# A change to a kernel

A Trainium2 kernel in Tile for eight cores. Each change is traced through the code before it is run; then its result is given, and at the end why.

## The inputs

From the reference program:

~~~python
kernel_name = 'mk_seq_postln_d1_jaxref_r4_da0119'
~~~

The reference program's inputs, by name, type and shape, before any split over the cores:

~~~text
L0_attn_x: bfloat16 [8, 512, 256]
L0_attn_sf_w: bfloat16 [256, 256]
L0_attn_sf_b: bfloat16 [256]
L0_attn_mask: bfloat16 [256, 256]
L0_attn_wq: bfloat16 [256, 256]
L0_attn_bq: bfloat16 [256]
L0_attn_wk: bfloat16 [256, 256]
L0_attn_bk: bfloat16 [256]
L0_attn_wv: bfloat16 [256, 256]
L0_attn_bv: bfloat16 [256]
L0_attn_wo: bfloat16 [256, 256]
L0_attn_bo: bfloat16 [256]
L0_attn_ff1_w: bfloat16 [1024, 256]
L0_attn_ff1_b: bfloat16 [1024]
L0_attn_ff2_w: bfloat16 [256, 1024]
L0_attn_ff2_b: bfloat16 [256]
L0_attn_g1: bfloat16 [256]
L0_attn_b1: bfloat16 [256]
L0_attn_g2: bfloat16 [256]
L0_attn_b2: bfloat16 [256]
L0_attn_g3: bfloat16 [256]
L0_attn_b3: bfloat16 [256]
L0_ffn_centroids: bfloat16 [8, 256]
L0_ffn_ln_g: bfloat16 [8, 256]
L0_ffn_ln_b: bfloat16 [8, 256]
L0_ffn_w1: bfloat16 [8, 1024, 256]
L0_ffn_b1: bfloat16 [8, 1024]
L0_ffn_w2: bfloat16 [8, 256, 1024]
L0_ffn_b2: bfloat16 [8, 256]
~~~

## The kernel

This version passes the check below.

~~~python
import numpy as np
import concourse.bass as bass
from concourse import mybir
from concourse.libnrt import PhysicalAddress, get_dma_mask_from_physical, logical_to_physical_core_id
F32 = mybir.dt.float32
BF = mybir.dt.bfloat16
F16 = mybir.dt.float16
ALU = mybir.AluOpType
ACTF = mybir.ActivationFunctionType
AX = mybir.AxisListType
ALL = ("core_a", "core_b", "hbm")
GROUPS = [list(range(8))]
CAP = 128
SP = 256
def input_shard_spec():
    return {
        "L0_attn_x": (ALL, None, None),
        "L0_attn_ff1_w": (ALL, None),
        "L0_attn_ff2_w": (None, ALL),
        "L0_ffn_w1": (ALL, None, None),
        "L0_ffn_w2": (ALL, None, None),
        "L0_ffn_ln_g": (ALL, None),
        "L0_ffn_ln_b": (ALL, None),
        "L0_ffn_b1": (ALL, None),
    }
def kernel(tc, ins, outs):
    nc = tc.nc
    I = {k.replace("L0_attn_", "").replace("L0_ffn_", "e_"): v[:] for k, v in ins.items()}
    out = outs[0]
    with (
        tc.sbuf_pool(name="keep", bufs=1) as kp,
        tc.sbuf_pool(name="work", bufs=2) as wk,
        tc.psum_pool(name="ps", bufs=1) as ps,
        tc.manual_schedule(engines={mybir.EngineType.PE, mybir.EngineType.DVE, mybir.EngineType.Activation}),
    ):
        ring = [list(range(8)), 0]
        def set_ring(ids):
            ring[0], ring[1] = ids, 0
        def bank(shape, dt, name):
            b = ring[0][ring[1] % len(ring[0])]
            ring[1] += 1
            return ps.tile(shape, dt, name=name, tag="b%d" % b)
        xb = kp.tile([128, 4, 256], BF, name="xb")
        xsrc = I["x"][0].rearrange("(t p) f -> p t f", p=128)
        def load_nat(name, eng):
            t = kp.tile([128, 2, 256], BF, name="n_" + name)
            eng.dma_start(out=t[:], in_=I[name].rearrange("(o p) i -> p o i", p=128))
            return t
        def load_vecs(tile_, names, eng):
            r0 = 0
            for n in names:
                src = I[n]
                src = src.rearrange("(r f) -> r f", f=128) if len(src.shape) == 1 else src.rearrange("e (r f) -> (e r) f", f=128)
                k = src.shape[0]
                eng.dma_start(out=tile_[r0:r0 + k, :], in_=src)
                r0 += k
        ident = kp.tile([128, 128], BF, name="ident")
        nc.gpsimd.memset(ident[:], 0.0)
        nc.gpsimd.affine_select(out=ident[:], in_=ident[:], pattern=[[-1, 128]], compare_op=ALU.not_equal,
                                fill=1.0, base=0, channel_multiplier=1)
        vr0 = kp.tile([4, 128], BF, name="vr0")
        load_vecs(vr0, ["g1", "b1"], nc.scalar)
        nc.sync.dma_start(out=xb[:, 0:2], in_=xsrc[:, 0:2])
        nc.sync.dma_start(out=xb[:, 2:4], in_=xsrc[:, 2:4])
        tc.keep_in_program_order(nc.scalar.preload_act_table(ACTF.Sqrt))
        sfw_n = load_nat("sf_w", nc.sync)
        msk_n = load_nat("mask", nc.sync)
        rowb = kp.tile([1, 4, 256], BF, name="rowb")
        nc.sync.dma_start(out=rowb[:, 0, :], in_=I["sf_b"].unsqueeze(0))
        wq_n = load_nat("wq", nc.sync)
        wk_n = load_nat("wk", nc.sync)
        wv_n = load_nat("wv", nc.sync)
        eps_t = kp.tile([128, 1], F32, name="eps_t")
        nc.gpsimd.memset(eps_t[:], 1e-5)
        ones1 = kp.tile([1, 128], BF, name="ones1")
        nc.gpsimd.memset(ones1[:], 1.0)
        vrA = kp.tile([8, 128], BF, name="vrA")
        load_vecs(vrA, ["g2", "b2", "bq", "bk"], nc.gpsimd)
        ARR = np.zeros((128, 16), np.float32)
        p = np.arange(128)
        ARR[:, 0] = ((p // 16) % 2 == 0)
        ARR[:, 1] = ((p // 16) % 2 == 1)
        for e in range(8):
            ARR[:, 2 + e] = e * SP + p
        cst_d = nc.inline_tensor(ARR)
        cst = kp.tile([128, 16], F32, name="cst")
        nc.gpsimd.dma_start(out=cst[:], in_=cst_d[:])
        vrB = kp.tile([24, 128], BF, name="vrB")
        load_vecs(vrB, ["e_ln_g", "e_ln_b", "e_b1", "g3", "b3", "ff1_b"], nc.gpsimd)
        w1_n = kp.tile([128, 8, 256], BF, name="w1_n", tag="A")
        nc.sync.dma_start(out=w1_n[:], in_=I["e_w1"][0].rearrange("(c p) d -> p c d", p=128))
        w2_n = kp.tile([128, 2, 1024], BF, name="w2_n", tag="B")
        nc.sync.dma_start(out=w2_n[:], in_=I["e_w2"][0].rearrange("(o p) f -> p o f", p=128))
        ff1_n = kp.tile([128, 256], BF, name="ff1_n")
        nc.sync.dma_start(out=ff1_n[:], in_=I["ff1_w"])
        ff2_n = kp.tile([128, 2, 128], BF, name="ff2_n")
        nc.sync.dma_start(out=ff2_n[:], in_=I["ff2_w"].rearrange("(o p) i -> p o i", p=128))
        nc.sync.dma_start(out=rowb[:, 1, :], in_=I["bv"].unsqueeze(0))
        wo_n = load_nat("wo", nc.sync)
        nc.sync.dma_start(out=rowb[:, 2, :], in_=I["bo"].unsqueeze(0))
        nc.sync.dma_start(out=rowb[:, 3, :], in_=I["ff2_b"].unsqueeze(0))
        cen_n = kp.tile([8, 256], BF, name="cen_n")
        nc.sync.dma_start(out=cen_n[:], in_=I["e_centroids"])
        eb2 = kp.tile([8, 256], BF, name="eb2")
        nc.sync.dma_start(out=eb2[:], in_=I["e_b2"])
        caus = kp.tile([128, 128], BF, name="caus")
        nc.gpsimd.memset(caus[:], 1.0)
        nc.gpsimd.affine_select(out=caus[:], in_=caus[:], pattern=[[1, 128]], compare_op=ALU.is_ge,
                                fill=0.0, base=0, channel_multiplier=-1)
        va = kp.tile([128, 4, 16, 17], BF, name="va")
        nc.gpsimd.memset(va[:, :, :, 16:17], 1.0)
        act_copy, dve_copy = nc.scalar.copy, nc.vector.tensor_copy
        def warm(n):
            if n:
                junk = bank([128, 4, 128], F32, "junk")
                for _ in range(n):
                    nc.tensor.matmul(junk[:], lhsT=ident[:], rhs=ident[:].unsqueeze(1).broadcast_to([128, 4, 128]),
                                     start=True, stop=True)
        def ln_stats(src_of, name):
            mv = wk.tile([128, 2, 2], F32, name="mv_" + name, bufs=2)
            sts = []
            for i in range(2):
                st = wk.tile([128, 6], F32, name="st", bufs=4)
                nc.vector.bn_stats(out=st[:], in_=src_of(i))
                sts.append(st)
            for i in range(2):
                nc.vector.bn_aggr(out=mv[:, i, :], in_=sts[i][:])
            return mv
        def ln_sd(mv, name):
            sd = wk.tile([128, 2], F32, name="sd_" + name, bufs=2)
            nc.scalar.activation(out=sd[:], in_=mv[:, :, 1], func=ACTF.Sqrt, bias=eps_t[:], scale=1.0)
            return sd
        def ln_apply(src_of, mv, sd, name):
            rs = wk.tile([128, 2], F32, name="rs_" + name, bufs=2)
            nc.vector.reciprocal(out=rs[:], in_=sd[:])
            xhs = []
            for i in range(2):
                xh = wk.tile([128, 256], BF, name="xh", bufs=4)
                nc.vector.tensor_scalar(out=xh[:], in0=src_of(i), scalar1=mv[:, i, 0:1], scalar2=rs[:, i:i + 1],
                                        op0=ALU.subtract, op1=ALU.mult)
                xhs.append(xh)
            return xhs
        def pair_T(xhs):
            tr = bank([128, 2, 256], BF, "tr")
            for i in range(2):
                for k in range(2):
                    nc.tensor.transpose(out=tr[:, k, i * 128:(i + 1) * 128], in_=xhs[i][:, k * 128:(k + 1) * 128],
                                        identity=ident[:])
            return tr
        def affine_evac(dst, tr, h, g, b):
            for k in range(2):
                nc.scalar.activation(out=dst[:, k, h * 256:(h + 1) * 256], in_=tr[:, k, :], func=ACTF.Identity,
                                     scale=g(k), bias=b(k))
        def weight_T(nat):
            tr = bank([128, 2, 256], BF, "trw")
            for k in range(2):
                for o in range(2):
                    nc.tensor.transpose(out=tr[:, k, o * 128:(o + 1) * 128], in_=nat[:, o, k * 128:(k + 1) * 128],
                                        identity=ident[:])
            return tr
        def weight_out(tr, name, copy):
            wt = kp.tile([128, 2, 256], BF, name="t_" + name)
            copy(out=wt[:], in_=tr[:])
            return wt
        def vec_T(rows, n):
            tr = bank([128, n], BF, "trv")
            nc.tensor.transpose(out=tr[:], in_=rows[:], identity=ident[0:n, 0:n])
            return tr
        def vec_out(tr, n, name):
            c = kp.tile([128, n], F32, name=name)
            nc.vector.tensor_copy(out=c[:], in_=tr[:])
            return c
        def bias_bank(brow, name):
            acc = bank([128, 2, 256], F32, name)
            nc.tensor.matmul(acc[:], lhsT=ones1[:], rhs=rowb[:, brow:brow + 1, :].broadcast_to([1, 2, 256]),
                             start=True, stop=True)
            return acc
        def add_mm(dst, lhsT, rhs):
            nc.tensor.matmul(dst, lhsT=lhsT, rhs=rhs, start=False, stop=True, skip_group_check=True)
        x1 = kp.tile([128, 4, 256], F32, name="x1", tag="G")
        lnT = kp.tile([128, 2, 512], BF, name="ln1T", tag="lnT_a")
        xp = lambda h: (lambda i: xb[:, 2 * h + i])
        x1p = lambda h: (lambda i: x1[:, 2 * h + i])
        warm(5)
        mv0 = ln_stats(xp(0), "a0")
        mv1 = ln_stats(xp(1), "a1")
        sd0, sd1 = ln_sd(mv0, "a0"), ln_sd(mv1, "a1")
        xh0 = ln_apply(xp(0), mv0, sd0, "a0")
        trv0 = vec_T(vr0, 4)
        tr0 = pair_T(xh0)
        c0 = vec_out(trv0, 4, "c0")
        W_n = kp.tile([128, 2, 256], BF, name="W_n")
        nc.vector.tensor_tensor(out=W_n[:], in0=sfw_n[:], in1=msk_n[:], op=ALU.mult)
        xh1 = ln_apply(xp(1), mv1, sd1, "a1")
        trs = weight_T(W_n)
        sfT = weight_out(trs, "sf", dve_copy)
        tr1 = pair_T(xh1)
        g1c, b1c = (lambda k: c0[:, k:k + 1]), (lambda k: c0[:, 2 + k:3 + k])
        affine_evac(lnT, tr0, 0, g1c, b1c)
        affine_evac(lnT, tr1, 1, g1c, b1c)
        accs1 = [bias_bank(0, "acc") for _ in range(2)]
        s2 = []
        trq = weight_T(wq_n)
        for h in range(2):
            for i in range(2):
                t = 2 * h + i
                for k in range(2):
                    add_mm(accs1[h][:, i, :], lnT[:, k, t * 128:(t + 1) * 128], sfT[:, k, :])
        trk = weight_T(wk_n)
        trv = weight_T(wv_n)
        trA = vec_T(vrA, 8)
        def x1_add(h):
            nc.vector.tensor_tensor(out=x1[:, 2 * h:2 * h + 2], in0=accs1[h][:], in1=xb[:, 2 * h:2 * h + 2], op=ALU.add)
        x1_add(0)
        mv0 = ln_stats(x1p(0), "b0")
        wqT = weight_out(trq, "wq", act_copy)
        sd0 = ln_sd(mv0, "b0")
        x1_add(1)
        xh0 = ln_apply(x1p(0), mv0, sd0, "b0")
        mv1 = ln_stats(x1p(1), "b1")
        cA = vec_out(trA, 8, "cA")
        wkT = weight_out(trk, "wk", act_copy)
        sd1 = ln_sd(mv1, "b1")
        xh1 = ln_apply(x1p(1), mv1, sd1, "b1")
        q4b = kp.tile([128, 2], F32, name="q4b")
        nc.vector.tensor_scalar(out=q4b[:], in0=cA[:, 4:6], scalar1=0.25, scalar2=None, op0=ALU.mult)
        kb1 = kp.tile([128, 2], F32, name="kb1")
        nc.vector.tensor_scalar(out=kb1[:], in0=cA[:, 6:8], scalar1=cst[:, 1:2], scalar2=None, op0=ALU.mult)
        ln2T = kp.tile([128, 2, 512], BF, name="ln2T", tag="lnT_b")
        g2c, b2c = (lambda k: cA[:, k:k + 1]), (lambda k: cA[:, 2 + k:3 + k])
        WL = 4096 + 16
        wp = kp.tile([128, WL], BF, name="wp", tag="D")
        w1t = kp.tile([128, 2, 1024], BF, name="w1t", tag="H")
        def w1_block(k, copy):
            trb = bank([128, 1024], BF, "trb")
            for c in range(8):
                nc.tensor.transpose(out=trb[:, c * 128:(c + 1) * 128], in_=w1_n[:, c, k * 128:(k + 1) * 128],
                                    identity=ident[:])
            copy(out=w1t[:, k, :], in_=trb[:])
        def w2_block(h, copy):
            trb = bank([128, 1024], BF, "trb2")
            for cc in range(4):
                for o in range(2):
                    c = 4 * h + cc
                    nc.tensor.transpose(out=trb[:, cc * 256 + o * 128:cc * 256 + (o + 1) * 128],
                                        in_=w2_n[:, o, c * 128:(c + 1) * 128], identity=ident[:])
            copy(out=wp[:, 2048 + h * 1024:2048 + (h + 1) * 1024], in_=trb[:])
        w1_block(0, act_copy)
        affine_evac(ln2T, pair_T(xh0), 0, g2c, b2c)
        w1_block(1, dve_copy)
        affine_evac(ln2T, pair_T(xh1), 1, g2c, b2c)
        wvT = weight_out(trv, "wv", dve_copy)
        ffp = kp.tile([128, 512], BF, name="ffp")
        def ff_block():
            trf = bank([128, 512], BF, "trf")
            for k in range(2):
                nc.tensor.transpose(out=trf[:, k * 128:(k + 1) * 128], in_=ff1_n[:, k * 128:(k + 1) * 128], identity=ident[:])
            for o in range(2):
                nc.tensor.transpose(out=trf[:, 256 + o * 128:256 + (o + 1) * 128], in_=ff2_n[:, o, :], identity=ident[:])
            nc.vector.tensor_copy(out=ffp[:], in_=trf[:])
        def w_finish():
            cB = vec_out(vec_T(vrB, 24), 24, "cB")
            for k in range(2):
                nc.gpsimd.tensor_scalar(out=wp[:, k * 1024:(k + 1) * 1024], in0=w1t[:, k, :], scalar1=cB[:, k:k + 1],
                                        scalar2=None, op0=ALU.mult)
            lbc = kp.tile([128, 2], BF, name="lbc")
            nc.vector.tensor_copy(out=lbc[:], in_=cB[:, 2:4])
            pb1 = bank([128, 8], F32, "pb1")
            for c in range(8):
                for k in range(2):
                    nc.tensor.matmul(pb1[:, c:c + 1], lhsT=w1t[:, k, c * 128:(c + 1) * 128], rhs=lbc[:, k:k + 1],
                                     start=(k == 0), stop=(k == 1))
            b1f = kp.tile([128, 8], F32, name="b1f")
            nc.vector.tensor_tensor(out=b1f[:], in0=pb1[:], in1=cB[:, 4:12], op=ALU.add)
            nc.vector.tensor_copy(out=wp[:, 4096:4104], in_=b1f[:])
            nc.vector.tensor_tensor(out=wp[:, 4104:4112], in0=b1f[:], in1=wp[:, 4096:4104], op=ALU.subtract)
            ffa = kp.tile([128, 8, 512], BF, name="ffa")
            wa = kp.tile([128, 8, WL], BF, name="wa")
            with tc.collective(replica_groups=GROUPS, shared_outs=[ffa[:], wa[:]], sems=2) as cc:
                m0, m1 = cc.sems
                inc0 = cc.remote_dma_broadcast_einops(ffa[:], ffp[:], remote_sem=m0, repeat="R p f -> S p R f")
                inc1 = cc.remote_dma_broadcast_einops(wa[:], wp[:], remote_sem=m1, repeat="R p f -> S p R f")
                cc.wait_inc(m0, inc0, acquire=[ffa[:]])
                cc.wait_inc(m1, inc1, acquire=[wa[:]])
            return cB, ffa, wa
        qT = kp.tile([128, 2, 512], BF, name="qT", tag="I")
        kTm = kp.tile([128, 2, 2, 512], BF, name="kTm", tag="F")
        def qk(o, which):
            pq = bank([128, 512], F32, "pq")
            for k in range(2):
                nc.tensor.matmul(pq[:], lhsT=(wqT if which == "q" else wkT)[:, k, o * 128:(o + 1) * 128], rhs=ln2T[:, k, :],
                                 start=(k == 0), stop=(k == 1))
            if which == "q":
                nc.scalar.activation(out=qT[:, o, :], in_=pq[:], func=ACTF.Identity, scale=0.25, bias=q4b[:, o:o + 1])
            elif which == "k0":
                nc.vector.tensor_scalar(out=kTm[:, 0, o, :], in0=pq[:], scalar1=cA[:, 6 + o:7 + o], scalar2=cst[:, 0:1],
                                        op0=ALU.add, op1=ALU.mult)
            else:
                nc.scalar.activation(out=kTm[:, 1, o, :], in_=pq[:], func=ACTF.Identity, scale=cst[:, 1:2],
                                     bias=kb1[:, o:o + 1])
        def v_proj(hh):
            pv = bias_bank(1, "pv")
            for i in range(2):
                t = 2 * hh + i
                for k in range(2):
                    add_mm(pv[:, i, :], ln2T[:, k, t * 128:(t + 1) * 128], wvT[:, k, :])
            nc.vector.tensor_copy(out=va[:, 2 * hh:2 * hh + 2, :, 0:16], in_=pv[:].rearrange("p t (h d) -> p t h d", d=16))
        ctxn = kp.tile([128, 4, 256], BF, name="ctxn")
        rounds = {}
        def open_round(r):
            att = kp.tile([128, 5120], BF, name="att", tag="att%d" % (r % 2))
            rounds[r] = (att[:, 0:2048].rearrange("p (h k q) -> p h k q", h=4, k=4),
                         att[:, 2048:4096].rearrange("p (h q) -> p h q", h=4),
                         att[:, 4096:5120].rearrange("p (j q) -> p j q", j=4))
        def score_mm(r, dst, j, kc, q0):
            c, par = r // 2, r % 2
            nc.tensor.matmul(dst, lhsT=kTm[32 * j:32 * j + 32, par, c, kc * 128:(kc + 1) * 128],
                             rhs=qT[32 * j:32 * j + 32, c, q0:q0 + dst.shape[1]], start=True, stop=True)
        def scores_diag(r):
            aD = rounds[r][0]
            dt = [bank([128, 4, 128], F32, "sd") for _ in range(4)]
            for kc in range(4):
                for j in range(4):
                    score_mm(r, dt[j][:, kc, :], j, kc, kc * 128)
            for j in range(4):
                nc.vector.scalar_tensor_tensor(out=aD[:, j], in0=dt[j][:], scalar=0.0,
                                               in1=caus[:].unsqueeze(1).broadcast_to([128, 4, 128]),
                                               op0=ALU.max, op1=ALU.mult)
        def scores_off(r, js):
            aO = rounds[r][1]
            ot = {j: bank([128, 512], F32, "so") for j in js}
            for kc, lo, hi in ((0, 0, 384), (2, 384, 512)):
                for j in js:
                    score_mm(r, ot[j][:, lo:hi], j, kc, (kc + 1) * 128)
            for j in js:
                nc.scalar.activation(out=aO[:, j], in_=ot[j][:], func=ACTF.Relu)
        def scores_kc1(r):
            aP = rounds[r][2]
            for j in range(4):
                pt = bank([128, 256], F32, "sp")
                score_mm(r, pt[:], j, 1, 256)
                nc.scalar.activation(out=aP[:, j], in_=pt[:], func=ACTF.Relu)
        def av(r, qcs, cx):
            aD, aO, aP = rounds[r]
            c, par = r // 2, r % 2
            for j in range(4):
                h = 8 * c + 2 * j + par
                for qi, qc in enumerate(qcs):
                    for kc in range(qc + 1):
                        if kc == qc:
                            lhs = aD[:, j, kc, :]
                        elif kc == 0:
                            lhs = aO[:, j, (qc - 1) * 128:qc * 128]
                        elif kc == 2:
                            lhs = aO[:, j, 384:512]
                        else:
                            lhs = aP[:, j, (qc - 2) * 128:(qc - 1) * 128]
                        nc.tensor.matmul(cx[:, qi, j, :], lhsT=lhs, rhs=va[:, kc, h, :], start=(kc == 0), stop=(kc == qc))
        def norm(r, qcs, cx):
            c, par, n = r // 2, r % 2, len(qcs)
            rec = wk.tile([128, n, 4, 1], F32, name="rec%d" % n, bufs=2)
            nc.vector.tensor_scalar(out=rec[:], in0=cx[:, :, :, 16:17], scalar1=1e-9, scalar2=None, op0=ALU.add)
            nc.vector.reciprocal(out=rec[:], in_=rec[:])
            dst = ctxn[:, qcs[0]:qcs[0] + n, c * 128:(c + 1) * 128].rearrange("p t (j s d) -> p t j s d", s=2, d=16)
            nc.vector.tensor_tensor(out=dst[:, :, :, par, :], in0=cx[:, :, :, 0:16],
                                    in1=rec[:].broadcast_to([128, n, 4, 16]), op=ALU.mult)
        def cx_tile(b, n):
            return ps.tile([128, n, 4, 17], F32, name="cx", tag="b%d" % b)
        ctxT = kp.tile([128, 2, 512], BF, name="ctxT")
        def ctx_T(c, hh):
            tr = bank([128, 2, 128], BF, "trc")
            for i in range(2):
                nc.tensor.transpose(out=tr[:, i, :], in_=ctxn[:, 2 * hh + i, c * 128:(c + 1) * 128], identity=ident[:])
            nc.scalar.copy(out=ctxT[:, c, hh * 256:(hh + 1) * 256].rearrange("p (t q) -> p t q", t=2), in_=tr[:])
        ALLQ = (0, 1, 2, 3)
        qk(0, "q")
        qk(0, "k0")
        qk(0, "k1")
        set_ring([0, 1, 2, 3, 4, 5, 6])
        open_round(0)
        scores_diag(0)
        scores_off(0, (0, 1, 2))
        v_proj(0)
        scores_off(0, (3,))
        scores_kc1(0)
        v_proj(1)
        w2_block(0, act_copy)
        w2_block(1, dve_copy)
        ff_block()
        cB, ffa, wa = w_finish()
        for r in range(1, 4):
            open_round(r)
            scores_diag(r)
            scores_off(r, (0, 1, 2))
            cx = cx_tile(7, 4)
            av(r - 1, ALLQ, cx)
            scores_off(r, (3,))
            scores_kc1(r)
            norm(r - 1, ALLQ, cx)
            if r == 1:
                qk(1, "q")
                qk(1, "k0")
                qk(1, "k1")
            if r == 2:
                woT = weight_out(weight_T(wo_n), "wo", dve_copy)
                ctx_T(0, 0)
                ctx_T(0, 1)
        pacc = []
        for h in range(2):
            acc = bias_bank(2, "acc2")
            for i in range(2):
                t = 2 * h + i
                add_mm(acc[:, i, :], ctxT[:, 0, t * 128:(t + 1) * 128], woT[:, 0, :])
            pacc.append(acc)
        cxa, cxb = bank([128, 2, 4, 17], F32, "cxa"), bank([128, 2, 4, 17], F32, "cxb")
        av(3, (0, 1), cxa)
        norm(3, (0, 1), cxa)
        av(3, (2, 3), cxb)
        ctx_T(1, 0)
        norm(3, (2, 3), cxb)
        def wo_finish(h):
            for i in range(2):
                t = 2 * h + i
                add_mm(pacc[h][:, i, :], ctxT[:, 1, t * 128:(t + 1) * 128], woT[:, 1, :])
        wo_finish(0)
        ctx_T(1, 1)
        wo_finish(1)
        triu = kp.tile([128, 128], BF, name="triu")
        nc.gpsimd.memset(triu[:], 1.0)
        nc.gpsimd.affine_select(out=triu[:], in_=triu[:], pattern=[[1, 128]], compare_op=ALU.is_gt,
                                fill=0.0, base=0, channel_multiplier=-1)
        onesb = kp.tile([128, 128], BF, name="onesb")
        nc.gpsimd.memset(onesb[:], 1.0)
        onesh = kp.tile([128, 128], F16, name="onesh")
        nc.gpsimd.memset(onesh[:], 1.0)
        zrow = kp.tile([1, 512], BF, name="zrow")
        nc.gpsimd.memset(zrow[:], 0.0)
        identf = kp.tile([128, 128], F32, name="identf")
        nc.gpsimd.tensor_copy(out=identf[:], in_=ident[:])
        iotah = kp.tile([128, 8, CAP], F16, name="iotah")
        nc.gpsimd.iota(iotah[:], pattern=[[SP, 8], [1, CAP]], base=0, channel_multiplier=0,
                       allow_small_or_imprecise_dtypes=True)
        ecst = kp.tile([128, 4, 8], F32, name="ecst")
        nc.gpsimd.iota(ecst[:], pattern=[[0, 4], [SP, 8]], base=0, channel_multiplier=0,
                       allow_small_or_imprecise_dtypes=True)
        rev8 = kp.tile([128, 4, 8], F32, name="rev8")
        nc.gpsimd.iota(rev8[:], pattern=[[0, 4], [-1, 8]], base=8, channel_multiplier=0,
                       allow_small_or_imprecise_dtypes=True)
        x0f = kp.tile([128, 4, 256], F32, name="x0f")
        x2 = kp.tile([128, 4, 256], F32, name="x2")
        x2p = lambda h: (lambda i: x2[:, 2 * h + i])
        ln3T = kp.tile([128, 2, 512], BF, name="ln3T", tag="lnT_a")
        def x2_add(h):
            nc.vector.tensor_tensor(out=x2[:, 2 * h:2 * h + 2], in0=pacc[h][:], in1=x1[:, 2 * h:2 * h + 2], op=ALU.add)
            for t in (2 * h, 2 * h + 1):
                nc.gpsimd.tensor_tensor(out=x0f[:, t], in0=xb[:, t], in1=x2[:, t], op=ALU.add)
        x2_add(0)
        mv0 = ln_stats(x2p(0), "c0")
        sd0 = ln_sd(mv0, "c0")
        x2_add(1)
        xh0 = ln_apply(x2p(0), mv0, sd0, "c0")
        mv1 = ln_stats(x2p(1), "c1")
        sd1 = ln_sd(mv1, "c1")
        xh1 = ln_apply(x2p(1), mv1, sd1, "c1")
        g3c, b3c = (lambda k: cB[:, 12 + k:13 + k]), (lambda k: cB[:, 14 + k:15 + k])
        f1b = lambda c: cB[:, 16 + c:17 + c]
        csum = kp.tile([8, 1], F32, name="csum")
        nc.vector.reduce_sum(out=csum[:], in_=cen_n[:], axis=AX.X)
        nc.vector.tensor_scalar(out=csum[:], in0=csum[:], scalar1=1.0 / 256, scalar2=None, op0=ALU.mult)
        cen_f = kp.tile([8, 256], F32, name="cen_f")
        nc.vector.tensor_scalar(out=cen_f[:], in0=cen_n[:], scalar1=csum[:], scalar2=None, op0=ALU.subtract)
        cT = kp.tile([128, 2, 8], F32, name="cT")
        def cen_T():
            trc = bank([128, 2, 8], F32, "trcen")
            for k in range(2):
                nc.tensor.transpose(out=trc[:, k, :], in_=cen_f[:, k * 128:(k + 1) * 128], identity=identf[0:8, 0:8])
            nc.scalar.copy(out=cT[:], in_=trc[:])
        set_ring([0, 1, 2, 3, 4, 5, 6])
        aff = ps.tile([128, 4, 8], F32, name="paff", tag="b7")
        warm(4)
        hT = kp.tile([128, 8, 512], BF, name="hT", tag="E")
        def ff1(h, cps):
            for cp in cps:
                ph = bank([128, 2, 256], F32, "ph")
                for ci in range(2):
                    c = 2 * cp + ci
                    for k in range(2):
                        nc.tensor.matmul(ph[:, ci, :], lhsT=ffa[:, c, k * 128:(k + 1) * 128],
                                         rhs=ln3T[:, k, h * 256:(h + 1) * 256], start=(k == 0), stop=(k == 1))
                for ci in range(2):
                    c = 2 * cp + ci
                    dst = hT[:, c, h * 256:(h + 1) * 256]
                    if cp % 2 == 0:
                        nc.scalar.activation(out=dst, in_=ph[:, ci, :], func=ACTF.Relu, bias=f1b(c))
                    else:
                        nc.vector.tensor_scalar(out=dst, in0=ph[:, ci, :], scalar1=f1b(c),
                                                scalar2=0.0, op0=ALU.add, op1=ALU.max)
        u = kp.tile([128, 4, 256], F32, name="u", tag="C")
        x2x = kp.tile([128, 4, 256], F32, name="x2x", tag="A")
        xg = kp.tile([128, 4, 256], BF, name="xg", tag="I")
        xT = kp.tile([128, 2, 512], F32, name="xT", tag="B")
        up = lambda h: (lambda i: u[:, 2 * h + i])
        def ff2(t):
            acc = bank([128, 256], F32, "acc3")
            nc.tensor.matmul(acc[:], lhsT=ones1[:], rhs=rowb[:, 3, :], start=True, stop=False)
            for c in range(8):
                nc.tensor.matmul(acc[:], lhsT=hT[:, c, t * 128:(t + 1) * 128], rhs=ffa[:, c, 256:512],
                                 start=False, stop=(c == 7))
            nc.vector.tensor_tensor(out=u[:, t], in0=acc[:], in1=x0f[:, t], op=ALU.add)
        def u_T(t):
            tr = bank([128, 2, 128], F32, "trx")
            for k in range(2):
                nc.tensor.transpose(out=tr[:, k, :], in_=u[:, t, k * 128:(k + 1) * 128], identity=identf[:])
            nc.scalar.copy(out=xT[:, :, t * 128:(t + 1) * 128], in_=tr[:])
        def raw_aff(t):
            for k in range(2):
                nc.tensor.matmul(aff[:, t, :], lhsT=xT[:, k, t * 128:(t + 1) * 128], rhs=cT[:, k, :],
                                 start=(k == 0), stop=(k == 1))
        r1 = kp.tile([128, 4], F32, name="r1")
        rr4 = kp.tile([128, 4], F32, name="rr4")
        post = {}
        def post_a(h):
            mv = ln_stats(up(h), "post%d" % h)
            post[h] = mv, ln_sd(mv, "post%d" % h)
        def post_b(h):
            mv, sd = post[h]
            r = r1[:, 2 * h:2 * h + 2]
            nc.vector.reciprocal(out=r, in_=sd[:])
            vv = wk.tile([128, 2], F32, name="vv", bufs=2)
            nc.vector.tensor_tensor(out=vv[:], in0=r, in1=r, op=ALU.mult)
            nc.vector.tensor_tensor(out=vv[:], in0=vv[:], in1=mv[:, :, 1], op=ALU.mult)
            sd2 = wk.tile([128, 2], F32, name="sd2", bufs=2)
            nc.scalar.activation(out=sd2[:], in_=vv[:], func=ACTF.Sqrt, bias=eps_t[:], scale=1.0)
            r2 = wk.tile([128, 2], F32, name="r2", bufs=2)
            nc.vector.tensor_scalar(out=r2[:], in0=r, scalar1=2.0, scalar2=None, op0=ALU.mult)
            for i in range(2):
                t = 2 * h + i
                nc.gpsimd.tensor_scalar(out=x2x[:, t], in0=u[:, t], scalar1=mv[:, i, 0:1], scalar2=r2[:, i:i + 1],
                                        op0=ALU.subtract, op1=ALU.mult)
            post[h] = mv, sd2
        def post_c(h):
            mv, sd2 = post[h]
            rr = rr4[:, 2 * h:2 * h + 2]
            nc.vector.reciprocal(out=rr, in_=sd2[:])
            nc.vector.tensor_tensor(out=rr, in0=rr, in1=r1[:, 2 * h:2 * h + 2], op=ALU.mult)
        def post_d(t):
            mv = post[t // 2][0]
            nc.vector.tensor_scalar(out=xg[:, t], in0=u[:, t], scalar1=mv[:, t % 2, 0:1], scalar2=rr4[:, t:t + 1],
                                    op0=ALU.subtract, op1=ALU.mult)
        affine_evac(ln3T, pair_T(xh0), 0, g3c, b3c)
        ff1(0, (0, 1))
        affine_evac(ln3T, pair_T(xh1), 1, g3c, b3c)
        ff1(0, (2, 3))
        ff1(1, (0, 1))
        cen_T()
        ff1(1, (2, 3))
        ff2(0)
        ff2(1)
        post_a(0)
        ff2(2)
        u_T(0)
        u_T(1)
        post_b(0)
        ff2(3)
        raw_aff(0)
        raw_aff(1)
        post_c(0)
        u_T(2)
        post_d(0)
        raw_aff(2)
        warm(1)
        u_T(3)
        post_a(1)
        post_d(1)
        raw_aff(3)
        post_b(1)
        warm(4)
        amax = kp.tile([128, 4, 1], F32, name="amax")
        nc.vector.reduce_max(out=amax[:], in_=aff[:], axis=AX.X)
        eq = kp.tile([128, 4, 8], F32, name="eq")
        nc.vector.tensor_tensor(out=eq[:], in0=aff[:], in1=amax[:].broadcast_to([128, 4, 8]), op=ALU.is_equal)
        nc.vector.tensor_tensor(out=eq[:], in0=eq[:], in1=rev8[:], op=ALU.mult)
        first = kp.tile([128, 4, 1], F32, name="first")
        nc.vector.reduce_max(out=first[:], in_=eq[:], axis=AX.X)
        oneh = kp.tile([128, 4, 8], BF, name="oneh")
        nc.vector.tensor_tensor(out=oneh[:], in0=rev8[:], in1=first[:].broadcast_to([128, 4, 8]), op=ALU.is_equal)
        pcum = bank([128, 4, 8], F32, "pcum")
        nc.tensor.matmul(pcum[:], lhsT=triu[:], rhs=oneh[:], start=True, stop=False)
        for t in range(3):
            m = 3 - t
            nc.tensor.matmul(pcum[:, t + 1:4, :], lhsT=onesb[:], rhs=oneh[:, t:t + 1, :].broadcast_to([128, m, 8]),
                             start=False, stop=(t == 2))
        warm(4)
        post_c(1)
        post_d(2)
        post_d(3)
        posn = kp.tile([128, 4, 8], F32, name="posn")
        nc.vector.scalar_tensor_tensor(out=posn[:], in0=pcum[:], scalar=float(SP - 1), in1=ecst[:], op0=ALU.min, op1=ALU.add)
        nc.vector.tensor_tensor(out=posn[:], in0=posn[:], in1=oneh[:], op=ALU.mult)
        slot = kp.tile([128, 4, 1], F32, name="slot")
        nc.vector.reduce_sum(out=slot[:], in_=posn[:], axis=AX.X)
        P = kp.tile([128, 4, 8, CAP], BF, name="P", tag="D")
        for h in range(2):
            for t in range(4):
                nc.vector.tensor_scalar(out=P[:, t, 4 * h:4 * h + 4], in0=iotah[:, 4 * h:4 * h + 4], scalar1=slot[:, t, :],
                                        scalar2=None, op0=ALU.is_equal)
        alin = kp.tile([128, 4], F32, name="alin")
        nc.gpsimd.tensor_tensor(out=alin[:], in0=amax[:].rearrange("p t o -> p (t o)"), in1=r1[:], op=ALU.mult)
        alpha = kp.tile([128, 4], F32, name="alpha")
        nc.scalar.activation(out=alpha[:], in_=alin[:], func=ACTF.Sigmoid)
        nc.scalar.preload_act_table(ACTF.Sqrt)
        ohT = kp.tile([8, 512], BF, name="ohT")
        set_ring([0, 1, 2, 3, 4, 5])
        accs = [ps.tile([128, 2, 256], F32, name="facc", tag="b%d" % i) for i in (6, 7)]
        xsT = kp.tile([128, 2, 8, CAP], BF, name="xsT", tag="F")
        def gather(h):
            pg = [bank([128, 4, CAP], F32, "pg") for _ in range(2)]
            for t in range(4):
                for k in range(2):
                    nc.tensor.matmul(pg[k][:], lhsT=xg[:, t, k * 128:(k + 1) * 128], rhs=P[:, t, 4 * h:4 * h + 4],
                                     start=(t == 0), stop=(t == 3))
            for k in range(2):
                (dve_copy if k else act_copy)(out=xsT[:, k, 4 * h:4 * h + 4], in_=pg[k][:])
        gather(0)
        gather(1)
        troh = bank([8, 512], BF, "troh")
        for t in range(4):
            nc.tensor.transpose(out=troh[:, t * 128:(t + 1) * 128], in_=oneh[:, t, :], identity=ident[:])
        nc.scalar.copy(out=ohT[:], in_=troh[:])
        b1a = kp.tile([128, 8, 8], F32, name="b1a")
        nc.vector.tensor_tensor(out=b1a[:], in0=wa[:, :, 4096:4104], in1=wa[:, :, 4104:4112], op=ALU.add)
        PT = kp.tile([128, 8, 512], BF, name="PT", tag="E")
        Y = kp.tile([128, 8, 256], BF, name="Y", tag="G")
        sb = kp.tile([128, 512], F16, name="sb")
        def slot_rows():
            psb = bank([128, 512], F32, "psb")
            for t in range(4):
                dg = wk.tile([128, 128], F16, name="dg", bufs=4)
                nc.vector.tensor_scalar(out=dg[:], in0=ident[:], scalar1=slot[:, t, :], scalar2=None, op0=ALU.mult)
                nc.tensor.matmul(psb[:, t * 128:(t + 1) * 128], lhsT=onesh[:], rhs=dg[:], start=True, stop=True)
            nc.scalar.copy(out=sb[:], in_=psb[:])
        def combine_init():
            for i in range(2):
                nc.tensor.matmul(accs[i][:].rearrange("p t f -> p (t f)"), lhsT=zrow[:, 0:128], rhs=zrow[:], start=True, stop=True)
                for j in range(2):
                    t = 2 * i + j
                    nc.tensor.matmul(accs[i][:, j, :], lhsT=ohT[:, t * 128:(t + 1) * 128], rhs=eb2[:], start=False, stop=True,
                                     skip_group_check=True)
        hts = {}
        def mm1(e):
            ht = wk.tile([128, 8, CAP], BF, name="ht", bufs=3)
            b1 = b1a[:, e]
            for g in range(2):
                ph = bank([128, 4, CAP], F32, "ph1")
                for cc in range(4):
                    c = 4 * g + cc
                    for k in range(2):
                        nc.tensor.matmul(ph[:, cc, :], lhsT=wa[:, e, k * 1024 + c * 128:k * 1024 + (c + 1) * 128],
                                         rhs=xsT[:, k, e, :], start=(k == 0), stop=(k == 1))
                for cc in range(4):
                    c = 4 * g + cc
                    if g == 0:
                        nc.scalar.activation(out=ht[:, c, :], in_=ph[:, cc, :], func=ACTF.Relu, bias=b1[:, c:c + 1])
                    else:
                        nc.vector.tensor_scalar(out=ht[:, c, :], in0=ph[:, cc, :], scalar1=b1[:, c:c + 1], scalar2=0.0,
                                                op0=ALU.add, op1=ALU.max)
            hts[e] = ht
        def mm2(e):
            py = bank([128, 256], F32, "py")
            for c in range(8):
                nc.tensor.matmul(py[:], lhsT=hts[e][:, c, :], rhs=wa[:, e, 2048 + c * 256:2048 + (c + 1) * 256],
                                 start=(c == 0), stop=(c == 7))
            nc.scalar.copy(out=Y[:, e, :], in_=py[:])
            nc.vector.tensor_scalar(out=PT[:, e, :], in0=sb[:], scalar1=cst[:, 2 + e:3 + e], scalar2=None,
                                    op0=ALU.is_equal)
        def comb(e):
            for t in range(4):
                nc.tensor.matmul(accs[t // 2][:, t % 2, :], lhsT=PT[:, e, t * 128:(t + 1) * 128], rhs=Y[:, e, :],
                                 start=False, stop=True, skip_group_check=True)
        mm1(0)
        mm1(1)
        slot_rows()
        combine_init()
        mm2(0)
        for e in range(2, 8):
            mm1(e)
            mm2(e - 1)
            comb(e - 2)
        comb(6)
        mm2(7)
        comb(7)
        ob = kp.tile([128, 4, 256], BF, name="ob", tag="H")
        og = [kp.tile([128, 2, 8, 256], BF, name="og", tag="att%d" % i) for i in range(2)]
        fin = {}
        def fin_a(t):
            z = wk.tile([128, 256], F32, name="z", bufs=3)
            nc.vector.scalar_tensor_tensor(out=z[:], in0=accs[t // 2][:, t % 2, :], scalar=alpha[:, t:t + 1], in1=x2x[:, t],
                                           op0=ALU.mult, op1=ALU.add)
            st = wk.tile([128, 6], F32, name="st", bufs=4)
            nc.vector.bn_stats(out=st[:], in_=z[:])
            mv = wk.tile([128, 2], F32, name="mvf", bufs=4)
            nc.vector.bn_aggr(out=mv[:], in_=st[:])
            sd = wk.tile([128, 1], F32, name="sdf", bufs=4)
            nc.scalar.activation(out=sd[:], in_=mv[:, 1:2], func=ACTF.Sqrt, bias=eps_t[:], scale=1.0)
            fin[t] = z, mv, sd
        def fin_b(t):
            z, mv, sd = fin[t]
            rs = wk.tile([128, 1], F32, name="rsf", bufs=4)
            nc.vector.reciprocal(out=rs[:], in_=sd[:])
            nc.vector.tensor_scalar(out=ob[:, t], in0=z[:], scalar1=mv[:, 0:1], scalar2=rs[:],
                                    op0=ALU.subtract, op1=ALU.mult)
        fin_a(0)
        for t in range(1, 4):
            fin_a(t)
            fin_b(t - 1)
        fin_b(3)
        dst = out.rearrange("r (t p) f -> t p r f", p=128)
        n_eng = None
        with tc.collective(replica_groups=GROUPS, shared_outs=[og[0][:], og[1][:]], sems=4) as cc:
            for arm in tc.SwitchCoreId([mybir.EngineType.Pool, mybir.EngineType.SP], n=256):
                rank = arm.logical % 8
                here = lambda r: logical_to_physical_core_id(arm.logical - rank + r, arm.node_id_4, trn_type="TRN2")
                if rank == 0:
                    cc.wait_entry_barrier(synchronizes=[og[0][:], og[1][:]])
                    for t in range(4):
                        nc.sync.dma_start(out=dst[t][:, 0], in_=ob[:, t])
                        n = sum(get_dma_mask_from_physical(here(r), here(0)).bit_count() for r in range(1, 8))
                        cc.wait_inc(cc.sems[t], n, acquire=[og[t // 2][:, t % 2]])
                        nc.sync.dma_start(out=dst[t][:, 1:8], in_=og[t // 2][:, t % 2, 1:8])
                else:
                    to = PhysicalAddress.from_phys(here(0), node_id=arm.node_id_4)
                    for t in range(4):
                        cc.remote_dma(og[t // 2][:, t % 2, rank], ob[:, t], remote_sem=cc.sems[t], pid=to.pnc,
                                      routing_id=to.rid, dma_engine_mask=get_dma_mask_from_physical(here(rank), here(0)))
~~~

## The check

Each version is built for the chip and then run in the instruction-level simulator with its race detector on. The run must end, and the outputs must be finite and agree with the reference within bounds. A version can fail by a data race, a semaphore race, a deadlock, NaN or inf, wrong values, a read of memory that it has not written, or a refusal by the build. The simulator fills memory that was never written with NaN and refuses most reads of bytes that still belong to an earlier tile. Tile gives a tile its slot at its first write; tiles of one tag take their slots in the order in which the code first writes them, while other ready work may be reordered; a deadlock over slots is found when the kernel is built.

## Change 1, to the kernel above

~~~diff
--- before.py
+++ after.py
@@ -97,7 +97,8 @@
         nc.sync.dma_start(out=ff2_n[:], in_=I["ff2_w"].rearrange("(o p) i -> p o i", p=128))
         nc.sync.dma_start(out=rowb[:, 1, :], in_=I["bv"].unsqueeze(0))
         wo_n = load_nat("wo", nc.sync)
-        nc.sync.dma_start(out=rowb[:, 2, :], in_=I["bo"].unsqueeze(0))
+        bo_bc = kp.tile([128, 256], BF, name="bo_bc")
+        nc.sync.dma_start(out=bo_bc[:], in_=I["bo"].unsqueeze(0).broadcast_to([128, 256]))
         nc.sync.dma_start(out=rowb[:, 3, :], in_=I["ff2_b"].unsqueeze(0))
         cen_n = kp.tile([8, 256], BF, name="cen_n")
         nc.sync.dma_start(out=cen_n[:], in_=I["e_centroids"])
@@ -107,7 +108,8 @@
         nc.gpsimd.memset(caus[:], 1.0)
         nc.gpsimd.affine_select(out=caus[:], in_=caus[:], pattern=[[1, 128]], compare_op=ALU.is_ge,
                                 fill=0.0, base=0, channel_multiplier=-1)
-        va = kp.tile([128, 4, 16, 17], BF, name="va")
+        va = kp.tile([128, 4, 16, 32], BF, name="va")
+        nc.gpsimd.memset(va[:, :, :, 17:32], 0.0)
         nc.gpsimd.memset(va[:, :, :, 16:17], 1.0)
         act_copy, dve_copy = nc.scalar.copy, nc.vector.tensor_copy
         def warm(n):
@@ -140,17 +142,20 @@
                                         op0=ALU.subtract, op1=ALU.mult)
                 xhs.append(xh)
             return xhs
-        def pair_T(xhs):
-            tr = bank([128, 2, 256], BF, "tr")
-            for i in range(2):
+        def pair_T(xhs, dst, h, g, b, dve=True):
+            trs = [bank([128, 256], BF, "tr") for _ in range(2)]
+            for k in range(2):
+                for i in range(2):
+                    nc.tensor.transpose(out=trs[k][:, i * 128:(i + 1) * 128], in_=xhs[i][:, k * 128:(k + 1) * 128],
+                                        identity=ident[:])
+            def evac():
                 for k in range(2):
-                    nc.tensor.transpose(out=tr[:, k, i * 128:(i + 1) * 128], in_=xhs[i][:, k * 128:(k + 1) * 128],
-                                        identity=ident[:])
-            return tr
-        def affine_evac(dst, tr, h, g, b):
-            for k in range(2):
-                nc.scalar.activation(out=dst[:, k, h * 256:(h + 1) * 256], in_=tr[:, k, :], func=ACTF.Identity,
-                                     scale=g(k), bias=b(k))
+                    d = dst[:, k, h * 256:(h + 1) * 256]
+                    if k and dve:
+                        nc.vector.tensor_scalar(out=d, in0=trs[k][:], scalar1=g(k), scalar2=b(k), op0=ALU.mult, op1=ALU.add)
+                    else:
+                        nc.scalar.activation(out=d, in_=trs[k][:], func=ACTF.Identity, scale=g(k), bias=b(k))
+            return evac
         def weight_T(nat):
             tr = bank([128, 2, 256], BF, "trw")
             for k in range(2):
@@ -187,17 +192,17 @@
         sd0, sd1 = ln_sd(mv0, "a0"), ln_sd(mv1, "a1")
         xh0 = ln_apply(xp(0), mv0, sd0, "a0")
         trv0 = vec_T(vr0, 4)
-        tr0 = pair_T(xh0)
+        g1c, b1c = (lambda k: c0[:, k:k + 1]), (lambda k: c0[:, 2 + k:3 + k])
+        ev0 = pair_T(xh0, lnT, 0, g1c, b1c, dve=False)
         c0 = vec_out(trv0, 4, "c0")
         W_n = kp.tile([128, 2, 256], BF, name="W_n")
         nc.vector.tensor_tensor(out=W_n[:], in0=sfw_n[:], in1=msk_n[:], op=ALU.mult)
         xh1 = ln_apply(xp(1), mv1, sd1, "a1")
         trs = weight_T(W_n)
         sfT = weight_out(trs, "sf", dve_copy)
-        tr1 = pair_T(xh1)
-        g1c, b1c = (lambda k: c0[:, k:k + 1]), (lambda k: c0[:, 2 + k:3 + k])
-        affine_evac(lnT, tr0, 0, g1c, b1c)
-        affine_evac(lnT, tr1, 1, g1c, b1c)
+        ev1 = pair_T(xh1, lnT, 1, g1c, b1c)
+        ev0()
+        ev1()
         accs1 = [bias_bank(0, "acc") for _ in range(2)]
         s2 = []
         trq = weight_T(wq_n)
@@ -207,7 +212,6 @@
                 for k in range(2):
                     add_mm(accs1[h][:, i, :], lnT[:, k, t * 128:(t + 1) * 128], sfT[:, k, :])
         trk = weight_T(wk_n)
-        trv = weight_T(wv_n)
         trA = vec_T(vrA, 8)
         def x1_add(h):
             nc.vector.tensor_tensor(out=x1[:, 2 * h:2 * h + 2], in0=accs1[h][:], in1=xb[:, 2 * h:2 * h + 2], op=ALU.add)
@@ -231,25 +235,34 @@
         WL = 4096 + 16
         wp = kp.tile([128, WL], BF, name="wp", tag="D")
         w1t = kp.tile([128, 2, 1024], BF, name="w1t", tag="H")
-        def w1_block(k, copy):
+        def w1_T(k):
             trb = bank([128, 1024], BF, "trb")
             for c in range(8):
                 nc.tensor.transpose(out=trb[:, c * 128:(c + 1) * 128], in_=w1_n[:, c, k * 128:(k + 1) * 128],
                                     identity=ident[:])
+            return trb
+        def w1_block(k, copy):
+            trb = w1_T(k)
             copy(out=w1t[:, k, :], in_=trb[:])
-        def w2_block(h, copy):
+        def w2_T(h):
             trb = bank([128, 1024], BF, "trb2")
             for cc in range(4):
                 for o in range(2):
                     c = 4 * h + cc
                     nc.tensor.transpose(out=trb[:, cc * 256 + o * 128:cc * 256 + (o + 1) * 128],
                                         in_=w2_n[:, o, c * 128:(c + 1) * 128], identity=ident[:])
+            return trb
+        def w2_block(h, copy):
+            trb = w2_T(h)
             copy(out=wp[:, 2048 + h * 1024:2048 + (h + 1) * 1024], in_=trb[:])
         w1_block(0, act_copy)
-        affine_evac(ln2T, pair_T(xh0), 0, g2c, b2c)
-        w1_block(1, dve_copy)
-        affine_evac(ln2T, pair_T(xh1), 1, g2c, b2c)
-        wvT = weight_out(trv, "wv", dve_copy)
+        tb1 = w1_T(1)
+        tb2 = w2_T(0)
+        pair_T(xh0, ln2T, 0, g2c, b2c, dve=False)()
+        pair_T(xh1, ln2T, 1, g2c, b2c)()
+        dve_copy(out=w1t[:, 1, :], in_=tb1[:])
+        dve_copy(out=wp[:, 2048:3072], in_=tb2[:])
+        wvT = weight_out(weight_T(wv_n), "wv", dve_copy)
         ffp = kp.tile([128, 512], BF, name="ffp")
         def ff_block():
             trf = bank([128, 512], BF, "trf")
@@ -365,7 +378,7 @@
             nc.vector.tensor_tensor(out=dst[:, :, :, par, :], in0=cx[:, :, :, 0:16],
                                     in1=rec[:].broadcast_to([128, n, 4, 16]), op=ALU.mult)
         def cx_tile(b, n):
-            return ps.tile([128, n, 4, 17], F32, name="cx", tag="b%d" % b)
+            return ps.tile([128, n, 4, 32], F32, name="cx", tag="b%d" % b)
         ctxT = kp.tile([128, 2, 512], BF, name="ctxT")
         def ctx_T(c, hh):
             tr = bank([128, 2, 128], BF, "trc")
@@ -373,6 +386,7 @@
                 nc.tensor.transpose(out=tr[:, i, :], in_=ctxn[:, 2 * hh + i, c * 128:(c + 1) * 128], identity=ident[:])
             nc.scalar.copy(out=ctxT[:, c, hh * 256:(hh + 1) * 256].rearrange("p (t q) -> p t q", t=2), in_=tr[:])
         ALLQ = (0, 1, 2, 3)
+        x1b = kp.tile([128, 4, 256], F32, name="x1b", tag="A")
         qk(0, "q")
         qk(0, "k0")
         qk(0, "k1")
@@ -384,19 +398,12 @@
         scores_off(0, (3,))
         scores_kc1(0)
         v_proj(1)
-        w2_block(0, act_copy)
-        w2_block(1, dve_copy)
-        ff_block()
-        cB, ffa, wa = w_finish()
         for r in range(1, 4):
             open_round(r)
             scores_diag(r)
             scores_off(r, (0, 1, 2))
             cx = cx_tile(7, 4)
             av(r - 1, ALLQ, cx)
-            scores_off(r, (3,))
-            scores_kc1(r)
-            norm(r - 1, ALLQ, cx)
             if r == 1:
                 qk(1, "q")
                 qk(1, "k0")
@@ -405,26 +412,33 @@
                 woT = weight_out(weight_T(wo_n), "wo", dve_copy)
                 ctx_T(0, 0)
                 ctx_T(0, 1)
-        pacc = []
-        for h in range(2):
-            acc = bias_bank(2, "acc2")
-            for i in range(2):
-                t = 2 * h + i
-                add_mm(acc[:, i, :], ctxT[:, 0, t * 128:(t + 1) * 128], woT[:, 0, :])
-            pacc.append(acc)
-        cxa, cxb = bank([128, 2, 4, 17], F32, "cxa"), bank([128, 2, 4, 17], F32, "cxb")
+            scores_off(r, (3,))
+            scores_kc1(r)
+            norm(r - 1, ALLQ, cx)
+            if r == 1:
+                ff_block()
+                w2_block(1, dve_copy)
+                cB, ffa, wa = w_finish()
+            else:
+                warm(1)
+        cxa, cxb = bank([128, 2, 4, 32], F32, "cxa"), bank([128, 2, 4, 32], F32, "cxb")
         av(3, (0, 1), cxa)
         norm(3, (0, 1), cxa)
         av(3, (2, 3), cxb)
         ctx_T(1, 0)
         norm(3, (2, 3), cxb)
-        def wo_finish(h):
-            for i in range(2):
-                t = 2 * h + i
-                add_mm(pacc[h][:, i, :], ctxT[:, 1, t * 128:(t + 1) * 128], woT[:, 1, :])
-        wo_finish(0)
+        pacc = {}
+        def wo_proj(h):
+            for t in (2 * h, 2 * h + 1):
+                pacc[t] = bank([128, 256], F32, "acc2")
+                for c in range(2):
+                    nc.tensor.matmul(pacc[t][:], lhsT=ctxT[:, c, t * 128:(t + 1) * 128], rhs=woT[:, c, :],
+                                     start=(c == 0), stop=(c == 1))
+        wo_proj(0)
         ctx_T(1, 1)
-        wo_finish(1)
+        wo_proj(1)
+        for t in range(4):
+            nc.gpsimd.tensor_tensor(out=x1b[:, t], in0=x1[:, t], in1=bo_bc[:], op=ALU.add)
         triu = kp.tile([128, 128], BF, name="triu")
         nc.gpsimd.memset(triu[:], 1.0)
         nc.gpsimd.affine_select(out=triu[:], in_=triu[:], pattern=[[1, 128]], compare_op=ALU.is_gt,
@@ -451,8 +465,8 @@
         x2p = lambda h: (lambda i: x2[:, 2 * h + i])
         ln3T = kp.tile([128, 2, 512], BF, name="ln3T", tag="lnT_a")
         def x2_add(h):
-            nc.vector.tensor_tensor(out=x2[:, 2 * h:2 * h + 2], in0=pacc[h][:], in1=x1[:, 2 * h:2 * h + 2], op=ALU.add)
             for t in (2 * h, 2 * h + 1):
+                nc.vector.tensor_tensor(out=x2[:, t], in0=pacc[t][:], in1=x1b[:, t], op=ALU.add)
                 nc.gpsimd.tensor_tensor(out=x0f[:, t], in0=xb[:, t], in1=x2[:, t], op=ALU.add)
         x2_add(0)
         mv0 = ln_stats(x2p(0), "c0")
@@ -547,9 +561,9 @@
             mv = post[t // 2][0]
             nc.vector.tensor_scalar(out=xg[:, t], in0=u[:, t], scalar1=mv[:, t % 2, 0:1], scalar2=rr4[:, t:t + 1],
                                     op0=ALU.subtract, op1=ALU.mult)
-        affine_evac(ln3T, pair_T(xh0), 0, g3c, b3c)
+        pair_T(xh0, ln3T, 0, g3c, b3c)()
         ff1(0, (0, 1))
-        affine_evac(ln3T, pair_T(xh1), 1, g3c, b3c)
+        pair_T(xh1, ln3T, 1, g3c, b3c)()
         ff1(0, (2, 3))
         ff1(1, (0, 1))
         cen_T()
~~~

### Trace

1. The diff, hunk by hunk:
- `rowb[:, 2, :]` loses its load; new `bo_bc` [128, 256] BF is loaded by a broadcast DMA.
- `va` grows from 17 to 32 columns per head, with a memset of `17:32`.
- `pair_T` takes two banks, one per k, and returns `evac`; `affine_evac` goes. The k=1 part may run on VectorE.
- The first layer norm uses `ev0`, `ev1`.
- `trv = weight_T(wv_n)` moves later.
- `w1_T`/`w2_T` are split out; `tb1`, `tb2` are copied by VectorE after the `ln2T` evacuations.
- `cx_tile`, `cxa`, `cxb` are 32 wide.
- `x1b` is a new [128, 4, 256] F32 tile in tag "A".
- In the round loop, the last scores and `norm` move below the `if r == 1` / `if r == 2` blocks; `ff_block`, `w2_block(1)` and `w_finish` move into r == 1; `warm(1)` is added.
- `pacc` becomes four tiles with no bias row; `x1b` = `x1` + `bo_bc`; `x2_add` uses it.
- `ln3T` uses the new `pair_T`.

2. Does anything still read `rowb[:, 2, :]`? `bias_bank` is called with 0 in `accs1` and 1 in `v_proj`; the call with 2 is deleted. `ff2` reads row 3. No reader of row 2 remains. `bo_bc` is filled on all 128 partitions from a repeated source, which the Trainium skill allows for a DMA source. The bias then enters once, through `x1b`.

3. Who writes `va[..., 17:32]`? A GpSimd memset to 0.0 covers it, column 16 is set to 1.0, and `v_proj` writes `0:16` before `av` reads each kc. A `cx` tile is 4 × 4 × 32 × 4 = 2048 bytes, exactly one bank; `cxa` is 1024. Each `cx[:, qi, j, :]` group finishes its kc run before the next group's `start`, and clearing bits leaves finished data intact. This closes.

4. Do the early banks return before their contents are consumed? With ring 0..7: junk 0, `trv0` 1, `ev0` 2 and 3, `trs` 4, `ev1` 5 and 6, `accs1` 7 and 0, `trq` 1, `trk` 2, `trA` 3, w1 block 4, `tb1` 5, `tb2` 6. The `ln2T` pairs take 7, 0 and then 1, 2. The readers of those, `x1_add(0)`, `x1_add(1)`, and the copies of `trq` and `trk`, stand earlier in code. `wv` takes 3, after `cA`; `qk` takes 4, 5, 6, after the copies. No PE instruction has to wait on an evacuation printed after it.

5. Is `c0` defined when `g1c` is evaluated? The lambdas run only inside `evac()`, and `ev0()` follows `c0 = vec_out(...)`. The local `trs` in `pair_T` does not clash with the outer one. `tensor_scalar` with two [P,1] F32 scalars reading PSUM and writing SBUF is legal on VectorE: there is one PSUM tensor input.

6. Can tag "A" lock? Order of first writes is `w1_n`, `x1b`, `x2x`. The readers of `w1_n` are `w1_T(0)` and `w1_T(1)`, long before; the readers of `x1b` are the two `x2_add` calls, before `post_b` writes `x2x`. All are 4096 bytes. `x1` gets its last reader in the GpSimd adds, ahead of `Y` in tag "G". No cycle appears. SBUF growth is 1920 + 512 bytes, small.

7. Does the `w2` split cover `wp`? `tb2` fills 2048:3072 and `w2_block(1)` fills 3072:4096 before `w_finish` broadcasts. Covered. The collective itself is unchanged.

8. The round loop, run by hand. The new order inside one trip is `open_round`, `scores_diag`, `scores_off(r, (0, 1, 2))`, `av(r - 1, ...)`, the `if` blocks, `scores_off(r, (3,))`, `scores_kc1(r)`, `norm(r - 1, ALLQ, cx)`.
Trip r=1: `av(0)`, then `qk(1, ...)`, which needs only `ln2T`; then `norm(0)`. There c=0, par=0, so `dst[:, :, :, 0, :]` is written: of each 32 columns in `ctxn[:, :, 0:128]`, columns 0..15.
Trip r=2: `av(1)`, then `weight_T(wo_n)`, `ctx_T(0, 0)`, `ctx_T(0, 1)`, and only afterwards `norm(1)`.

9. Which bytes does `ctx_T(0, 0)` need in trip 2? It transposes `ctxn[:, 2 * hh + i, c * 128:(c + 1) * 128]`, which is t = 0, 1 and columns 0..127. The even-head halves come from `norm(0)`. The odd-head halves (columns 16..31, 48..63, 80..95, 112..127) come only from `norm(1)`, with c = 1 // 2 = 0, par = 1. Could any other line write them? `ctxn` is written only through `dst` in `norm`, it has no memset, and it shares its tag with no earlier tile. `norm(2)` and `norm(3)` write columns 128..255. So 64 of the 128 columns are unwritten at that point.

10. Could the scheduler move `norm(1)` ahead? PE, VectorE and Activation are named in `tc.manual_schedule`, and dependencies follow the code order: the later `norm(1)` write becomes a write after the transpose's read, so it waits for the transpose. The wrong order is therefore fixed, not repaired. In the passing version `norm(r - 1, ...)` stood above the `if r == 2` block, so both halves were present.

11. What follows from the read? The simulator's fill in those bytes is NaN. A PE transpose against `ident` moves it into the bank `"trc"`, from which `nc.scalar.copy` fills `ctxT[:, 0, ...]`; `wo_proj` contracts `ctxT` with `woT`, so every `x2` element depends on those bytes. `ctxT` for c=0 is never rewritten. The trips' banks are not at fault: in r=2 the ring goes on with evacuations before each reuse.

12. Remaining places: `wo_proj` uses complete start/stop groups in separate banks, and the eighth ring slot falls on the bank of `cxa`, already read by `norm(3, (0, 1), cxa)`. `ctx_T(1, ...)` comes after both `norm(2)` and the matching `norm(3)`. The `ln3T` pairs are evacuated at once.

13. Weighing: the one fault is certain on every schedule, the read by `ctx_T(0, *)` of the odd-head columns of `ctxn` before `norm(1)` writes them. It should first show as a read of never-written memory; NaN downstream is the same fault seen later. No build refusal, race or slot cycle was found ahead of it.

Verdict before the run: it reads memory that it has not written, or goes out of bounds (chance of passing: 3 in 100).

### Result

The version produced NaN or inf.

~~~text
concourse.bass_interp.WorkerFailure: Worker process crashed during simulation: 1 (exit code 1), 2 (exit code 1), 3 (exit code 1), 4 (exit code 1), 5 (exit code 1), 6 (exit code 1), 7 (exit code 1), 8 (exit code 1)
Worker 1 raised bass_rust.NonfiniteError: trc_695 has 16384 nan elements, 50%
(The other workers' errors are in this exception's `raised`, and on stderr.)
~~~

## Trying a fix

Step 9 found this fault. `trc_695` is the bank `"trc"` of `ctx_T`, 128 × 2 × 128 = 32768 elements; the 16384 NaN, 50%, match step 9's 64 of 128 columns. Both `ctx_T(0, ...)` calls need a place after `norm(1)`; woT and the new score order stay.

~~~diff
--- before.py
+++ after.py
@@ -411,6 +411,4 @@
             if r == 2:
                 woT = weight_out(weight_T(wo_n), "wo", dve_copy)
-                ctx_T(0, 0)
-                ctx_T(0, 1)
             scores_off(r, (3,))
             scores_kc1(r)
@@ -422,4 +420,7 @@
             else:
                 warm(1)
+            if r == 2:
+                ctx_T(0, 0)
+                ctx_T(0, 1)
         cxa, cxb = bank([128, 2, 4, 32], F32, "cxa"), bank([128, 2, 4, 32], F32, "cxb")
         av(3, (0, 1), cxa)
~~~

After `norm(1)` both head halves of `ctxn[:, :, 0:128]` are written, so the transposes read only written bytes. The ring serves the same number of banks in trip 2, in another order; every earlier bank's reader stands earlier in code, so no slot cycle should arise. The last ring positions, `cxa` included, are unchanged. The remaining risk is a later fault that the crash hid, perhaps around `x1b` or the collectives; none shows in the code. Chance of passing: 91 in 100.

The patched version passed the check.

The run confirms the placement: with both `ctx_T(0, ...)` calls below `norm(1)` the version passes the simulated check; it was not run on a chip. The patch cures the fault, adds no wait or barrier, and keeps the rest of the change. It gives up having these transposes ahead of trip 2's last scores in PE's program order. Trip r == 3, after `scores_diag(r)`, should also do, since `norm(1)` is above it and `wo_proj` below. No race or slot fault had been hidden.

## Why change 1 failed

The deciding rule comes from the code and the check: a later write does not feed an earlier read, and dependencies follow program order, so the schedule cannot repair the order. Before the change, `norm(r - 1, ALLQ, cx)` stood above the `if r == 2:` block, and that alone protected the two calls.

On a chip the run is harmed too: nothing fills those bytes, so `wo_proj` would contract stale SBUF contents with `woT` and the outputs would be wrong (not run).

The trace in hindsight. The cause was reached and named rightly in step 9; the main miss is how it would show.

Step 13, "It should first show as a read of never-written memory": the message is a NonfiniteError. Step 11's NaN was the first sign, not a later one.

Step 8, "which needs only `ln2T`": `qk` also reads `wqT`, `wkT`, `q4b`, `cA`, `cst` and `kb1`, all written earlier.

The other numbers recount: 2048 and 1024 bytes for `cx` and `cxa`, 1920 + 512 growth, the bank walk, the eighth slot on the bank of `cxa`. The patched version's pass bears out, for the simulator, what steps 2 and 6 say of the broadcast load and of tag "A".

To carry over. When a change leaves a pipelined loop's consumer above the producer of the same trip, run each trip in which the consumer runs and list which slices of the shared buffer are written by then; here half the heads in the columns of `ctxn` that `ctx_T(0, 0)` and `ctx_T(0, 1)` read were not.
